# A change to a kernel

A Trainium2 kernel in raw Bass. Each change is traced through the code before it is run; then its result is given, and at the end why.

## The inputs

From the reference program:

~~~python
kernel_name = 'mk_cond_seq_d2_seqx_r4_11c476'
~~~

The reference program's inputs, by name, type and shape:

~~~text
x: float32 [64, 64, 256]
cond_1024: float32 [64, 256]
mask_BxSxSx11_ik0: int32 [64, 64, 64, 11]
L0_cond_W_self: float32 [256, 512]
L0_cond_b_self: float32 [256]
L0_cond_w_bias: float32 [11]
L0_cond_b_bias: float32 []
L0_cond_Wq: float32 [2, 256, 256]
L0_cond_bq: float32 [2, 256]
L0_cond_Wk: float32 [2, 256, 256]
L0_cond_bk: float32 [2, 256]
L0_cond_Wout: float32 [2, 16, 16, 256]
L0_cond_bout: float32 [2, 256]
L1_cond_Wqkv: float32 [256, 768]
L1_cond_bqkv: float32 [768]
L1_cond_Wproj: float32 [256, 256]
L1_cond_bproj: float32 [256]
L1_cond_W1: float32 [256, 1024]
L1_cond_b1: float32 [1024]
L1_cond_W2: float32 [1024, 256]
L1_cond_b2: float32 [256]
L1_cond_Wt: float32 [256, 1536]
L1_cond_bt: float32 [1536]
L1_cond_g1: float32 [256]
L1_cond_be1: float32 [256]
L1_cond_g2: float32 [256]
L1_cond_be2: float32 [256]
~~~

## The kernel

This version passes the check below. Parts that the changes do not touch are left out, as marked.

~~~python
from contextlib import ExitStack
import numpy as np
import concourse.bass as bass
import concourse.mybir as mybir
F32 = mybir.dt.float32
I32 = mybir.dt.int32
ALU = mybir.AluOpType
ACT = mybir.ActivationFunctionType
AX = mybir.AxisListType
NB = 64
N = 64
T = NB * N
M = 20
L = 11
GB = 4
GT = GB * N
NG = NB // GB
NEG = -9000000000000000.0
EPS = 1e-05
VEC = {}
_at = 0
for _name, _w in (("bself", 2), ("bq0", 2), ("bq1", 2), ("bk0", 2), ("bk1", 2), ("bo0", 2), ("bo1", 2),
                  ("bqkv", 6), ("bproj", 2), ("b1", 8), ("b2", 2), ("bt", 12),
                  ("g1", 2), ("be1", 2), ("g2", 2), ("be2", 2), ("wb", 11), ("bb", 1)):
    VEC[_name] = (_at, _at + _w)
    _at += _w
NV = _at
# ... lines 28 to 34 stand in the diff
    def __init__(self, sem):
        self.sem, self.count, self.ops, self.seen = sem, 0, [], {}
    def wait(self, tokens):
        for sem, value in tokens:
            if self.seen.get(id(sem), 0) < value:
                self.seen[id(sem)] = value
                self.ops.append(lambda e, sem=sem, value=value: e.wait_ge(sem, value))
    def do(self, fn, *after, signal=True):
        for tokens in after:
            self.wait(tokens if isinstance(tokens, list) else [tokens])
        if not signal:
            self.ops.append(fn)
            return None
        self.count += 1
        self.ops.append(lambda e: fn(e).then_inc(self.sem, 1))
        return (self.sem, self.count)
# ... lines 51 to 53 left out
class Dma:
    def __init__(self, sem):
        self.sem, self.count = sem, 0
    def start(self, queue, out, in_, *after):
        for tokens in after:
            queue.wait(tokens if isinstance(tokens, list) else [tokens])
        self.count += 16
        queue.ops.append(lambda e: e.dma_start(out, in_).then_inc(self.sem, 16))
        return (self.sem, self.count)
def build(nc, xT, adj, condT, wS, wL0, wT, wA, wM1, wM2, vecs, ident_in, tmpl_in, own_in, outT):
    scratch = nc.dram_tensor("vw_scratch", [NG, MP, 2 * GB * 256], F32)
    scratch = scratch.ap() if hasattr(scratch, "ap") else scratch
    ctx = ExitStack()
    with ctx:
        def sb(name, shape, dt=F32):
            return ctx.enter_context(nc.sbuf_tensor(name, shape, dt))
        def sem(name):
            return ctx.enter_context(nc.semaphore(name))
        PS = ctx.enter_context(nc.psum_tensor("PS", [128, 8, 512], F32))
        pe, dve, act, pool, sp = (Queue(sem(n)) for n in ("s_pe", "s_dve", "s_act", "s_pool", "s_sp"))
        vec = sb("vec", [128, NV])
        ident = sb("ident", [128, 128])
# ... lines 76 to 86 stand in the diff
        mA1 = sb("mA1", [128, 2, 64])
        mB1 = sb("mB1", [128, 2, 64])
        mA2 = sb("mA2", [128, 2, 64])
        mB2 = sb("mB2", [128, 2, 64])
        qb = sb("qb", [128, 2, 64])
# ... lines 92 to 183 stand in the diff
        turn = [0]
        def bank():
            turn[0] = (turn[0] + 1) % 8
            return turn[0]
        wt_sb = view(X[:, :, :].rearrange("p c t -> p (c t)")[:, 5120:8192], (2, 1536))
        def v(name, c=0, w=1):
            a = VEC[name][0] + c
            return vec[:, a:a + w]
        def spread(ap, n):
            return ap.unsqueeze(len(ap.shape)).to_broadcast([*ap.shape, n])
        def mm(out, lhsT, rhs, start, stop, *after, signal=False):
            return pe.do(lambda e: e.matmul(out, lhsT, rhs, start=start, stop=stop), *after, signal=signal)
        def tr(out, in_, *after, signal=False):
            return pe.do(lambda e: e.transpose(out, in_, ident[:, :]), *after, signal=signal)
        def tt(q, out, a, b, op, *after):
            return q.do(lambda e: e.tensor_tensor(out, a, b, op), *after)
        def stt(out, a, scalar, b, op0, op1, *after):
            return dve.do(lambda e: e.scalar_tensor_tensor(out=out, in0=a, scalar=scalar, in1=b, op0=op0, op1=op1),
                          *after)
        def ts(out, a, s1, s2, op0, op1, *after):
            if s2 is None:
                return dve.do(lambda e: e.tensor_scalar(out, a, s1, None, op0), *after)
            return dve.do(lambda e: e.tensor_scalar(out, a, s1, s2, op0, op1), *after)
        def reduce(out, a, op, *after):
            return dve.do(lambda e: e.tensor_reduce(out, a, AX.X, op), *after)
        def func(out, a, f, *after, **kw):
            return act.do(lambda e: e.activation(out, a, f, **kw), *after)
        def zero(q, ap, *after):
            return q.do(lambda e: e.memset(ap, 0.0), *after)
        def dense(k, weights, acts, *after, n=GT):
            for c in range(2):
                for j in range(2):
                    a = mm(PS[:, k, c * n:(c + 1) * n], weights(j, c), acts(j), j == 0, j == 1, bank_free[k], *after,
                           signal=(c == 1 and j == 1))
# ... lines 218 to 245 stand in the diff
        k = bank()
        a = dense(k, lambda j, c: wSx[:, 2 + j, c * 128:(c + 1) * 128], lambda j: cT[:, j, :], t_s, t_c, n=64)
        t_qb = dve.do(lambda e, k=k: e.tensor_copy(qb[:, :, :], PS[:, k, 0:128].rearrange("p (c b) -> p c b", c=2)), a)
        bank_free[k] = [t_qb]
        a = func(cE[:, :, :], cT[:, :, :], ACT.Exp, t_c, scale=-1.0)
        a = ts(cE[:, :, :], cE[:, :, :], 1.0, None, ALU.add, None, a)
        a = dve.do(lambda e: e.reciprocal(cE[:, :, :], cE[:, :, :]), a)
        t_silu = tt(dve, cE[:, :, :], cE[:, :, :], cT[:, :, :], ALU.mult, a)
        t_tp, t_ab = [], []
        def modulation():
            for h in range(2):
                k = bank()
                for c in range(6):
                    for j in range(2):
                        m = 6 * h + c
                        a = mm(PS[:, k, c * 64:(c + 1) * 64], wt_sb[:, j, m * 128:(m + 1) * 128], cE[:, j, :],
                               j == 0, j == 1, t_silu, t_wt, bank_free[k], signal=(c == 5 and j == 1))
                r = tt(dve, TP[:, 6 * h:6 * h + 6, :], PS[:, k, 0:384].rearrange("p (c b) -> p c b", c=6),
                       spread(v("bt", 6 * h, 6), 64), ALU.add, a)
                bank_free[k] = [r]
                t_tp.append(r)
            for A, B, g, be, sh in ((mA1, mB1, "g1", "be1", 0), (mA2, mB2, "g2", "be2", 6)):
                a = ts(TP[:, sh + 2:sh + 4, :], TP[:, sh + 2:sh + 4, :], 1.0, None, ALU.add, None, t_tp)
# ... lines 269 to 412 stand in the diff
                a = tr(PS[:, k, c * 128:(c + 1) * 128], X[:, c, lo:lo + 128], t_in, bank_free[k], signal=(c == 1))
            x = PS[:, k, 0:256]
            b = dve.do(lambda e: e.bn_stats(w.st[:, :], x), a)
# ... lines 416 to 422 stand in the diff
            for c in range(2):
                a = tr(PS[:, k, c * 128:(c + 1) * 128], w.xn[:, c * 128:(c + 1) * 128], b, bank_free[k], signal=(c == 1))
# ... lines 425 to 460 stand in the diff
            for c in range(2):
                t_q1 = func(s.q1[:, c, :], PS[:, k, c * GT:(c + 1) * GT], ACT.Identity, a, prev,
                            bias=bqs[:, 4 + c:5 + c], scale=0.25)
            bank_free[k] = [t_q1]
            yield
            t_v1 = []
            for i in range(2):
                k = bank()
                for j in range(2):
                    a = mm(PS[:, k, 0:256], s.h[:, j, i * 128:(i + 1) * 128], wQ[:, j, 512:768], j == 0, j == 1,
                           bank_free[k], signal=(j == 1))
                for b in range(2):
# ... lines 473 to 535 stand in the diff
                b = stt(s.y[:, c, :].rearrange("p (b n) -> p b n", n=N),
                        PS[:, k, c * GT:(c + 1) * GT].rearrange("p (b n) -> p b n", n=N), v(bias, c),
# ... lines 538 to 549 stand in the diff
                for c in range(2):
                    t_g2 = func(s.g[:, m + c, :], PS[:, k, c * GT:(c + 1) * GT], ACT.Gelu, a, prev, bias=v("b1", m + c))
                bank_free[k] = [t_g2]
                yield
            k = bank()
            for c in range(2):
# ... lines 556 to 588 stand in the diff
        def _(e):
            sp.run(e)
        @block.tensor
        def _(e):
            pe.run(e)
        @block.vector
        def _(e):
            dve.run(e)
        @block.scalar
        def _(e):
            act.run(e)
        @block.gpsimd
        def _(e):
            pool.run(e)
def kernel(**inputs):
# ... lines 604 to 611 left out
    adj = a["mask_BxSxSx11_ik0"]
# ... lines 613 to 615 left out
    wL0 = np.concatenate([Wq[0].T, Wq[1].T, Wk[0].T, Wk[1].T, Wo[0].reshape(256, 256).T, Wo[1].reshape(256, 256).T],
# ... lines 617 to 625 left out
    for c, (h0, h1) in enumerate(HEADS):
# ... lines 627 to 629 left out
    own = np.ascontiguousarray(np.repeat(tmpl[:, 0, 0, 16::17], 16, axis=1))
# ... lines 631 to 644 left out
~~~

## The check

Each version is built for the chip and then run in the instruction-level simulator with its race detector on. The run must end, and the outputs must be finite and agree with the reference within bounds. A version can fail by a data race, a semaphore race, a deadlock, NaN or inf, wrong values, a read of memory that it has not written, or a refusal by the build. The simulator fills memory that was never written with NaN and refuses most reads of bytes that still belong to an earlier tile.

## Change 1, to the kernel above

~~~diff
--- before.py
+++ after.py
@@ -28,7 +28,6 @@
 BLK = (0, 120, 200)
 HEADS = ((0, 6), (6, 12), (12, 16))
 ROW0 = (0, 0, 40)
-LEAD = 8
 MP = 24
 WIN = 96
 class Queue:
@@ -76,11 +75,8 @@
         ones = sb("ones", [128, 128])
         own = sb("own", [128, 256])
         half = sb("half", [128, 1])
-        wSx = sb("wSx", [128, 4, 256])
-        wG = sb("wG", [128, 2, 1536])
+        wU = sb("wU", [128, 4096])
         wQ = sb("wQ", [128, 2, 1024])
-        wm1 = sb("wm1", [128, 2, 1024])
-        wm2 = sb("wm2", [128, 8, 256])
         cT = sb("cT", [128, 2, 64])
         cE = sb("cE", [128, 2, 64])
         TP = sb("TP", [128, 12, 64])
@@ -92,92 +88,88 @@
         bqs = sb("bqs", [128, 6])
         bo = sb("bo", [128, 2])
         X = sb("X", [128, 2, T])
-        class Lane:
-            pass
-        class Carve:
-            def __init__(self, U):
-                self.U, self.at = U, 0
-            def __call__(self, *shape, p=128):
-                n = int(np.prod(shape))
-                ap = self.U[0:p, self.at:self.at + n]
-                self.at += n
-                return view(ap, shape)
         def view(ap, shape):
             names = "abcd"[:len(shape)]
             if len(shape) == 1:
                 return ap
             return ap.rearrange(f"p ({' '.join(names)}) -> p {' '.join(names)}", **dict(zip(names, shape)))
-        class Tile:
+        class Carve:
+            def __init__(self, U, at, end):
+                self.U, self.at, self.end = U, at, end
+            def __call__(self, *shape, p=128):
+                n = int(np.prod(shape))
+                assert self.at + n <= self.end
+                ap = self.U[0:p, self.at:self.at + n]
+                self.at += n
+                return view(ap, shape)
+        wSx = view(wU[:, 0:1024], (4, 256))
+        wG = view(wU[:, 1024:4096], (2, 1536))
+        wm1 = view(wU[:, 0:2048], (2, 1024))
+        wm2 = view(wU[:, 2048:4096], (8, 256))
+        class Buf:
             pass
-        USIZE = 13536
-        lanes = []
-        for i in range(2):
-            s = Lane()
-            U = sb(f"U{i}", [128, USIZE])
-            s.U = U
-            part = Carve(U)
+        SET, SIDE, TILE0, TILE1 = 6784, 1904, 1936, 2304
+        U = sb("U", [128, 3 * SET + 2 * SIDE + 2048 + 4 * TILE0])
+        sets, side, tile0, tile1, norm = ([Buf() for _ in range(n)] for n in (3, 2, 4, 4, 2))
+        for i, s in enumerate(sets):
+            part = Carve(U, i * SET, (i + 1) * SET)
             s.x = part(2, GT)
             s.sf = part(2, GT)
             s.Q0 = part(2, 2, GT)
             s.Kd0 = part(4, GB, 160)
             s.Vd0 = part(2, GB, 272)
-            s.Kr = part(4, 80)
-            s.Vw = part(2 * GB, 256, p=120)
-            s.t0 = [Tile(), Tile()]
-            for w in s.t0:
-                w.t = part(2, 328)
-                w.tmp = view(w.t.rearrange("p a b -> p (a b)")[:, 0:440], (40, L))
-                w.PT = part(2, 384)
-                w.o = part(2, 256)
-                w.ad = w.o.rearrange("p a b -> p (a b)")[:, 0:440].bitcast(I32)
-                w.u = part(2, 128)
-            flat = [w.PT.rearrange("p a b -> p (a b)")[:, 0:512] for w in s.t0]
-            s.nzq = view(flat[0], (2, GT))
-            s.Vr = flat[1][0:96, :]
-            s.kv = view(s.t0[0].u.rearrange("p a b -> p (a b)")[:, 0:2 * GB * MP], (2, GB, MP))
-            assert part.at <= USIZE
-            part = Carve(U)
+            part = Carve(U, i * SET, (i + 1) * SET)
             s.h = part(2, GT)
             s.q1 = part(2, GT)
             s.y = s.q1
             s.k1 = part(2, GT)
+            s.oT = s.k1
             s.Kd1 = part(2, GB, 512)
             s.Vd1w = part(GB * 272 + 64)
             s.Vd1 = view(s.Vd1w[:, 0:GB * 272], (GB, 8, 34))
-            s.oT = part(2, GT)
-            s.t1 = [Tile(), Tile()]
-            for w in s.t1:
-                w.xn = part(256)
-                w.o = w.xn
-                w.E = part(2, 512)
-                w.PT = part(8, 128)
-                w.md = view(w.PT.rearrange("p a b -> p (a b)")[:, 0:256], (2, 128))
-            assert part.at <= USIZE
             s.g = view(s.Kd1.rearrange("p a b c -> p (a b c)")[:, 0:8 * GT], (8, GT))
-            for j in range(2):
-                for w in (s.t0[j], s.t1[j]):
-                    w.bias = w.mx = w.rec = w.st = w.mv = w.rs = None
-                w = s.t0[j]
-                w.vb = sb(f"vb{i}{j}", [128, 40])
-                w.cd = sb(f"cd{i}{j}", [128, 40])
-                w.bias = sb(f"bias{i}{j}", [128, 40])
-                w.mx = sb(f"mx{i}{j}", [128, 2, 16])
-                w.rec = sb(f"rec{i}{j}", [128, 2, 16])
-                z = s.t1[j]
-                z.mx, z.rec = w.mx, w.rec
-                z.st = sb(f"st{i}{j}", [128, 6])
-                z.mv = sb(f"mv{i}{j}", [128, 2])
-                z.rs = sb(f"rs{i}{j}", [128, 1])
-            s.d_x = Dma(sem(f"d_x{i}"))
-            s.d_ad = Dma(sem(f"d_ad{i}"))
-            s.d_tm = Dma(sem(f"d_tm{i}"))
-            s.d_kd0 = Dma(sem(f"d_kd0{i}"))
-            s.d_vr = Dma(sem(f"d_vr{i}"))
-            s.d_vd = Dma(sem(f"d_vd{i}"))
-            s.d_kd1 = Dma(sem(f"d_kd1{i}"))
-            s.d_out = Dma(sem(f"d_out{i}"))
-            s.free = {}
-            lanes.append(s)
+            s.bias = [sb(f"bias{i}{j}", [128, 40]) for j in range(2)]
+            for n in ("d_x", "d_tm", "d_kd0", "d_vd", "d_kd1", "d_out"):
+                s.__dict__[n] = Dma(sem(n + str(i)))
+        at = 3 * SET
+        for i, w in enumerate(side):
+            part = Carve(U, at, at + SIDE)
+            at += SIDE
+            w.Kr = part(4, 80)
+            nz = part(512)
+            w.nzq = view(nz, (2, GT))
+            w.tmp = view(nz[:, 0:440], (40, L))
+            w.Vr = nz[0:96, :]
+            w.kv = part(2, GB, MP)
+            w.ad = part(2, 440).bitcast(I32)
+            w.d_ad, w.d_vr = Dma(sem(f"d_ad{i}")), Dma(sem(f"d_vr{i}"))
+            w.vb = sb(f"vb{i}", [128, 40])
+            w.cd = sb(f"cd{i}", [128, 40])
+        Vw = Carve(U, at, at + 2048)(GB, 2, 256, p=120)
+        at += 2048
+        for w in tile0:
+            part = Carve(U, at, at + TILE0)
+            at += TILE0
+            w.t = part(2, 328)
+            w.PT = part(2, 384)
+            w.o = part(2, 256)
+            w.u = view(w.o[:, 1, :], (2, 128))
+        for i, w in enumerate(norm):
+            part = Carve(U, 3 * SET, 3 * SET + SIDE)
+            part.at += i * 512
+            w.xn = part(256)
+            w.md = part(2, 128)
+            w.st = sb(f"st{i}", [128, 6])
+            w.mv = sb(f"mv{i}", [128, 2])
+            w.rs = sb(f"rs{i}", [128, 1])
+            w.free = []
+        for i, w in enumerate(tile1):
+            part = Carve(U, 3 * SET + SIDE + i * TILE1, U.shape[1])
+            w.o = part(256)
+            w.E = part(2, 512)
+            w.PT = part(8, 128)
+            w.mx = tile0[i].mx = sb(f"mx{i}", [128, 2, 16])
+            w.rec = tile0[i].rec = sb(f"rec{i}", [128, 2, 16])
         d_vec, d_c, d_s, d_id, d_g, d_t, d_q, d_m1, d_m2, d_own = (
             Dma(sem(n)) for n in ("d_vec", "d_c", "d_s", "d_id", "d_g", "d_t", "d_q", "d_m1", "d_m2", "d_own"))
         bank_free = [[] for _ in range(8)]
@@ -218,28 +210,28 @@
             return a
         t_vec = d_vec.start(sp, vec[:, :], vecs)
         t_c = d_c.start(sp, cT[:, :, :], condT.rearrange("(c p) b -> p c b", p=128))
-        t_s = d_s.start(sp, wSx[:, :, :], wS)
-        t_x, t_ad, t_x1, t_x2 = {}, {}, {}, {}
-        def load(g, *after):
-            s = lanes[g % 2]
-            t_x[g] = s.d_x.start(sp, s.x, xT.rearrange("(c p) t -> p c t", p=128)[:, :, g * GT:(g + 1) * GT], *after)
-            for i in range(2):
-                lo = g * GT + 128 * i
-                t_ad[g] = s.d_ad.start(sp, s.t0[i].ad, adj[lo:lo + 128, :], *after)
+        t_s = d_s.start(sp, wSx, wS)
+        t_x, t_ad, t_x1, t_x2, t_x3 = {}, {}, {}, {}, {}
+        def load(g):
+            s, w = sets[g % 3], side[g % 2]
+            t_x[g] = s.d_x.start(sp, s.x, xT.rearrange("(c p) t -> p c t", p=128)[:, :, g * GT:(g + 1) * GT],
+                                 t_x1.get(g - 3, []))
+            t_ad[g] = w.d_ad.start(sp, w.ad, adj.rearrange("(i p) c -> p i c", p=128)[:, 2 * g:2 * g + 2, :],
+                                   t_bias.get(g - 2, []))
+        t_bias = {}
         load(0)
-        t_g = d_g.start(sp, wG[:, :, :], wL0)
+        t_g = d_g.start(sp, wG, wL0)
         t_id = d_id.start(sp, ident[:, :], ident_in)
-        t_tm = [s.d_tm.start(sp, s.Vd0, tmpl_in) for s in lanes[:1]]
+        t_tm = [s.d_tm.start(sp, s.Vd0, tmpl_in) for s in sets[:1]]
+        t_own = d_own.start(sp, own[:, :], own_in)
         load(1)
         t_wt = d_t.start(sp, wt_sb, wT)
-        t_tm += [s.d_tm.start(sp, s.Vd0, tmpl_in) for s in lanes[1:]]
-        t_own = d_own.start(sp, own[:, :], own_in)
+        t_tm += [s.d_tm.start(sp, s.Vd0, tmpl_in) for s in sets[1:]]
         t_q = d_q.start(sp, wQ[:, :, :], wA)
-        t_m = [d_m1.start(sp, wm1[:, :, :], wM1), d_m2.start(sp, wm2[:, :, :], wM2)]
         t_half = pool.do(lambda e: e.memset(half[:, :], -0.5))
         t_ones = pool.do(lambda e: e.memset(ones[:, :], 1.0))
-        t_zero0 = [zero(dve, w.t[:, 1, 320:328]) for s in lanes for w in s.t0]
-        t_zero0 = t_zero0[-1:] + [zero(pool, s.Kd0) for s in lanes]
+        t_zero0 = [zero(pool if i < 2 else dve, s.Kd0) for i, s in enumerate(sets)]
+        t_pad = [zero(dve, w.t[:, :, 320:328]) for w in tile0][-1]
         t_bqs = [ts(bqs[:, 0:4], v("bq0", 0, 4), 0.25, None, ALU.mult, None, t_vec),
                  ts(bqs[:, 4:6], v("bqkv", 0, 2), 0.25, None, ALU.mult, None),
                  tt(dve, bo[:, :], v("bo0", 0, 2), v("bo1", 0, 2), ALU.add)]
@@ -269,144 +261,148 @@
                 t_ab.append(tt(dve, A[:, :, :], TP[:, sh + 2:sh + 4, :], spread(v(g, 0, 2), 64), ALU.mult, a))
                 b = tt(dve, B[:, :, :], TP[:, sh + 2:sh + 4, :], spread(v(be, 0, 2), 64), ALU.mult, a)
                 t_ab.append(tt(dve, B[:, :, :], B[:, :, :], TP[:, sh:sh + 2, :], ALU.add, b))
-        def both(*its):
-            its = list(its)
-            while its:
-                for it in list(its):
-                    if next(it, StopIteration) is StopIteration:
-                        its.remove(it)
-                yield
-        def graph(g):
-            s = lanes[g % 2]
-            prev = t_x1.get(g - 2, [])
+        ready0, ready1, ready2, t_side = {}, {}, {}, {}
+        def prepare0(g):
+            s, w = sets[g % 3], side[g % 2]
+            prev = t_x1.get(g - 3, [])
             bat = slice(g * GB, (g + 1) * GB)
+            if g + 1 < NG and g:
+                load(g + 1)
             k1, k2 = bank(), bank()
             for j in range(2):
                 a = mm(PS[:, k1, 0:GT], ones[:, :], s.x[:, j, :], j == 0, j == 1, t_x[g], t_ones, bank_free[k1],
                        signal=(j == 1))
             b = dense(k2, lambda j, c: wSx[:, j, c * 128:(c + 1) * 128], lambda j: s.x[:, j, :], t_s)
             nodes = PS[:, k1, 0:GT].rearrange("p (b n) -> p b n", n=N)
-            z = [stt(s.nzq[:, c, :].rearrange("p (b n) -> p b n", n=N), nodes, 0.0, spread(qb[:, c, bat], N),
-                     ALU.not_equal, ALU.mult, a, t_qb, prev) for c in range(2)]
+            z = [stt(w.nzq[:, c, :].rearrange("p (b n) -> p b n", n=N), nodes, 0.0, spread(qb[:, c, bat], N),
+                     ALU.not_equal, ALU.mult, a, t_qb, t_side.get(g - 2, [])) for c in range(2)]
             bank_free[k1] = [z[1]]
-            t_sf = [stt(s.sf[:, c, :], PS[:, k2, c * GT:(c + 1) * GT], v("bself", c), s.nzq[:, c, :], ALU.add, ALU.add,
-                        b, z[c]) for c in range(2)]
+            t_sf = [stt(s.sf[:, c, :], PS[:, k2, c * GT:(c + 1) * GT], v("bself", c), w.nzq[:, c, :], ALU.add, ALU.add,
+                        b, z[c], prev) for c in range(2)]
             bank_free[k2] = [t_sf[1]]
             t_kv = pool.do(lambda e: e.tensor_copy(
-                s.kv, s.sf.rearrange("p c (b n) -> p c b n", n=N)[:, :, :, 0:MP]), t_sf)
-            t_bias = []
-            for w in s.t0:
-                av = w.ad.rearrange("p (m l) -> p m l", l=L)
+                w.kv, s.sf.rearrange("p c (b n) -> p c b n", n=N)[:, :, :, 0:MP]), t_sf, t_side.get(g - 2, []))
+            if g == 0:
+                modulation()
+            t_bias[g] = []
+            for i in range(2):
+                av = w.ad[:, i, :].rearrange("p (m l) -> p m l", l=L)
                 wb = v("wb", 0, L).unsqueeze(1).to_broadcast([128, 40, L])
-                a = tt(dve, w.tmp, av, wb, ALU.mult, t_ad[g])
+                a = tt(dve, w.tmp, av, wb, ALU.mult, t_ad[g], t_sf)
                 b = reduce(w.vb[:, :], w.tmp, ALU.add, a)
                 a = reduce(w.cd[:, :], av, ALU.add)
                 a = ts(w.cd[:, :], w.cd[:, :], 0.0, NEG, ALU.is_le, ALU.mult, a)
-                t_bias.append(stt(w.bias[:, :], w.vb[:, :], v("bb"), w.cd[:, :], ALU.add, ALU.add, a, b))
-            yield
-            kv = [s.kv[:, j, :, :].rearrange("p b m -> p (b m)") for j in range(2)]
+                t_bias[g].append(stt(s.bias[i][:, :], w.vb[:, :], v("bb"), w.cd[:, :], ALU.add, ALU.add, a, b, prev))
+            yield
+            kv = [w.kv[:, j, :, :].rearrange("p b m -> p (b m)") for j in range(2)]
             k = bank()
             for dc in range(4):
                 for j in range(2):
                     a = mm(PS[:, k, dc * 96:(dc + 1) * 96], wG[:, j, 512 + dc * 128:512 + (dc + 1) * 128], kv[j],
                            j == 0, j == 1, t_kv, t_g, bank_free[k], signal=(dc == 3 and j == 1))
-            t_kr = tt(dve, s.Kr.rearrange("p c (b m) -> p c b m", m=M),
+            t_kr = tt(dve, w.Kr.rearrange("p c (b m) -> p c b m", m=M),
                       PS[:, k, 0:384].rearrange("p (c b m) -> p c b m", c=4, m=MP)[:, :, :, 0:M],
-                      spread(spread(v("bk0", 0, 4), GB), M), ALU.add, a)
+                      spread(spread(v("bk0", 0, 4), GB), M), ALU.add, a, t_side.get(g - 2, []))
             bank_free[k] = [t_kr]
+            k = bank()
+            for j in range(2):
+                a = mm(PS[0:96, k, :], kv[j], wG[:, j, 1024:1536], j == 0, j == 1, bank_free[k], signal=(j == 1))
+            a = func(w.Vr, PS[0:96, k, :], ACT.Copy, a, t_bias[g])
+            bank_free[k] = [a]
+            t_vr = w.d_vr.start(sp, scratch[g].rearrange("m (b e) -> b m e", b=GB), w.Vr, a)
             for h in range(8):
                 t_kd0 = s.d_kd0.start(
                     sp, s.Kd0[16 * h:16 * h + 16, :, :, 20 * h:20 * h + 20].rearrange("p c b m -> p (c b) m"),
-                    s.Kr[16 * h:16 * h + 16, :, :].rearrange("p c (b m) -> p (c b) m", m=M), t_kr, t_zero0, prev)
-            k = bank()
-            for j in range(2):
-                a = mm(PS[0:96, k, :], kv[j], wG[:, j, 1024:1536], j == 0, j == 1, bank_free[k], signal=(j == 1))
-            a = func(s.Vr, PS[0:96, k, :], ACT.Copy, a)
-            bank_free[k] = [a]
-            for b in range(GB):
-                t_vr = s.d_vr.start(sp, scratch[g].rearrange("m (d b e) -> m d b e", d=2, b=GB)[:, :, b, :],
-                                    s.Vr[MP * b:MP * b + MP, :].rearrange("r (d e) -> r d e", d=2), a)
-            t_vw = s.d_vd.start(sp, s.Vw.rearrange("r b e -> r (b e)"),
-                                scratch[g, 0:M, :].unsqueeze(0).to_broadcast([6, M, 2 * GB * 256]), t_vr, prev)
+                    w.Kr[16 * h:16 * h + 16, :, :].rearrange("p c (b m) -> p (c b) m", m=M), t_kr, t_zero0, prev)
+            t_vw = s.d_vd.start(sp, Vw.rearrange("r b d e -> r (b d e)"),
+                                scratch[g, 0:M, :].unsqueeze(0).to_broadcast([6, M, 2 * GB * 256]), t_vr,
+                                *[r[1] for r in [ready0.get(g - 1)] if r])
+            t_side[g] = [t_kd0, t_vr]
+            yield
+            t_q0 = []
+            for d in range(2):
+                k = bank()
+                a = dense(k, lambda j, c: wG[:, j, d * 256 + c * 128:d * 256 + (c + 1) * 128], lambda j: s.sf[:, j, :],
+                          t_sf)
+                for c in range(2):
+                    r = func(s.Q0[:, d, c, :], PS[:, k, c * GT:(c + 1) * GT], ACT.Identity, a, t_bqs, prev,
+                             bias=bqs[:, 2 * d + c:2 * d + c + 1], scale=0.25)
+                bank_free[k] = [r]
+                t_q0.append(r)
+                yield
+            yield
             t_vd = []
             for d in range(2):
                 t_vd.append(tt(dve if d else pool, s.Vd0[0:120, d, :, :].rearrange("p b (h e) -> p b h e", e=17)[:, :, :, 0:16],
-                               s.Vw[:, d * GB:(d + 1) * GB, :].rearrange("p b (h e) -> p b h e", e=16),
+                               Vw[:, :, d, :].rearrange("p b (h e) -> p b h e", e=16),
                                own[0:120, :].rearrange("p (h e) -> p h e", e=16).unsqueeze(1).to_broadcast([120, GB, 16, 16]),
                                ALU.mult, t_vw, t_tm, t_own, prev))
-            yield
-            t_q0 = []
+            if g == NG - 1:
+                t_m.extend([d_m1.start(sp, wm1, wM1, t_q0, t_vr, t_kr), d_m2.start(sp, wm2, wM2)])
+            ready0[g] = (t_q0, t_vd, t_kd0)
+            yield
+        t_m = []
+        def attend0(g, i):
+            s, w = sets[g % 3], tile0[2 * (g % 2) + i]
+            prev = t_x1.get(g - 2, [])
+            t_q0, t_vd, t_kd0 = ready0[g]
+            t_p = []
             for d in range(2):
                 k = bank()
-                a = dense(k, lambda j, c: wG[:, j, d * 256 + c * 128:d * 256 + (c + 1) * 128], lambda j: s.sf[:, j, :],
-                          t_sf)
                 for c in range(2):
-                    r = func(s.Q0[:, d, c, :], PS[:, k, c * GT:(c + 1) * GT], ACT.Identity, a, t_bqs,
-                             bias=bqs[:, 2 * d + c:2 * d + c + 1], scale=0.25)
+                    for b in range(2):
+                        a = mm(PS[64 * b:64 * b + 64, k, c * 160:(c + 1) * 160],
+                               s.Q0[:, d, c, (2 * i + b) * N:(2 * i + b + 1) * N], s.Kd0[:, 2 * d + c, 2 * i + b, :],
+                               True, True, t_q0[d], t_kd0, bank_free[k], signal=(c == 1 and b == 1))
+                t3 = w.t[:, d, 0:320].rearrange("p (h m) -> p h m", m=M)
+                a = tt(dve, t3, PS[:, k, 0:320].rearrange("p (h m) -> p h m", m=M),
+                       s.bias[i][:, d * M:(d + 1) * M].unsqueeze(1).to_broadcast([128, 16, M]), ALU.add, a, t_bias[g][i],
+                       prev)
+                bank_free[k] = [a]
+                b = reduce(w.mx[:, d, :], t3, ALU.max, a)
+                a = tt(pool, t3, t3, spread(w.mx[:, d, :], M), ALU.subtract, b)
+                t_p.append(func(w.t[:, d, 0:320], w.t[:, d, 0:320], ACT.Exp, a))
+                yield
+            t_pt = []
+            for d in range(2):
+                k = bank()
+                for c in range(3):
+                    a = tr(PS[:, k, c * 128:(c + 1) * 128], w.t[:, d, BLK[c]:BLK[c] + 128], t_p[d], t_id, t_pad,
+                           bank_free[k], signal=(c == 2))
+                t_pt.append(func(w.PT[:, d, :], PS[:, k, 0:384], ACT.Copy, a, prev))
+                bank_free[k] = [t_pt[d]]
+            yield
+            t_o = []
+            for d in range(2):
+                k = bank()
+                for c, (h0, h1) in enumerate(HEADS):
+                    lo, hi = 17 * h0, 17 * h1
+                    for b in range(2):
+                        a = mm(PS[64 * b:64 * b + 64, k, lo:hi], w.PT[:, d, c * 128 + 64 * b:c * 128 + 64 * b + 64],
+                               s.Vd0[:, d, 2 * i + b, lo:hi], True, True, t_pt[d], t_vd, bank_free[k],
+                               signal=(c == 2 and b == 1))
+                acc = PS[:, k, 0:272].rearrange("p (h e) -> p h e", e=17)
+                b = dve.do(lambda e, acc=acc, d=d: e.reciprocal(w.rec[:, d, :], acc[:, :, 16]), a)
+                r = tt(dve, w.o[:, d, :].rearrange("p (h e) -> p h e", e=16), acc[:, :, 0:16],
+                       spread(w.rec[:, d, :], 16), ALU.mult, b, prev)
                 bank_free[k] = [r]
-                t_q0.append(r)
-                yield
-            def attend(i):
-                w = s.t0[i]
-                t_p = []
-                for d in range(2):
-                    k = bank()
-                    for c in range(2):
-                        for b in range(2):
-                            a = mm(PS[64 * b:64 * b + 64, k, c * 160:(c + 1) * 160],
-                                   s.Q0[:, d, c, (2 * i + b) * N:(2 * i + b + 1) * N], s.Kd0[:, 2 * d + c, 2 * i + b, :],
-                                   True, True, t_q0[d], t_kd0, bank_free[k], signal=(c == 1 and b == 1))
-                    t3 = w.t[:, d, 0:320].rearrange("p (h m) -> p h m", m=M)
-                    a = tt(dve, t3, PS[:, k, 0:320].rearrange("p (h m) -> p h m", m=M),
-                           w.bias[:, d * M:(d + 1) * M].unsqueeze(1).to_broadcast([128, 16, M]), ALU.add, a, t_bias[i])
-                    bank_free[k] = [a]
-                    b = reduce(w.mx[:, d, :], t3, ALU.max, a)
-                    a = tt(pool, t3, t3, spread(w.mx[:, d, :], M), ALU.subtract, b)
-                    t_p.append(func(w.t[:, d, 0:320], w.t[:, d, 0:320], ACT.Exp, a, t_zero0))
-                    yield
-                t_pt = []
-                for d in range(2):
-                    k = bank()
-                    for c in range(3):
-                        a = tr(PS[:, k, c * 128:(c + 1) * 128], w.t[:, d, BLK[c]:BLK[c] + 128], t_p[d], t_id,
-                               bank_free[k], signal=(c == 2))
-                    t_pt.append(func(w.PT[:, d, :], PS[:, k, 0:384], ACT.Copy, a, t_vr))
-                    bank_free[k] = [t_pt[d]]
-                yield
-                t_o = []
-                for d in range(2):
-                    k = bank()
-                    for c, (h0, h1) in enumerate(HEADS):
-                        lo, hi = 17 * h0, 17 * h1
-                        for b in range(2):
-                            a = mm(PS[64 * b:64 * b + 64, k, lo:hi], w.PT[:, d, c * 128 + 64 * b:c * 128 + 64 * b + 64],
-                                   s.Vd0[:, d, 2 * i + b, lo:hi], True, True, t_pt[d], t_vd, bank_free[k],
-                                   signal=(c == 2 and b == 1))
-                    acc = PS[:, k, 0:272].rearrange("p (h e) -> p h e", e=17)
-                    b = dve.do(lambda e, acc=acc, d=d: e.reciprocal(w.rec[:, d, :], acc[:, :, 16]), a)
-                    r = tt(dve, w.o[:, d, :].rearrange("p (h e) -> p h e", e=16), acc[:, :, 0:16],
-                           spread(w.rec[:, d, :], 16), ALU.mult, b)
-                    bank_free[k] = [r]
-                    t_o.append(r)
-                a = tt(pool, w.o[:, 0, :], w.o[:, 0, :], w.o[:, 1, :], ALU.add, t_o)
-                yield
-                k = bank()
-                for c in range(2):
-                    b = tr(PS[:, k, c * 128:(c + 1) * 128], w.o[:, 0, c * 128:(c + 1) * 128], a, bank_free[k],
-                           signal=(c == 1))
-                ti = slice(i * 128, (i + 1) * 128)
-                a = tt(dve, w.u, PS[:, k, 0:256].rearrange("p (c t) -> p c t", c=2), s.sf[:, :, ti], ALU.add, b)
-                bank_free[k] = [a]
-                for c in range(2):
-                    r = func(w.u[:, c, :], w.u[:, c, :], ACT.Relu, a, t_bqs, bias=bo[:, c:c + 1])
-                lo = g * GT + i * 128
-                t_x1.setdefault(g, []).append(tt(pool, X[:, :, lo:lo + 128], w.u, s.x[:, :, ti], ALU.add, r, t_tp))
-                yield
-            yield from both(attend(0), attend(1))
-            if g + 2 < NG:
-                load(g + 2, t_x1[g])
+                t_o.append(r)
+            a = tt(pool, w.o[:, 0, :], w.o[:, 0, :], w.o[:, 1, :], ALU.add, t_o)
+            yield
+            k = bank()
+            for c in range(2):
+                b = tr(PS[:, k, c * 128:(c + 1) * 128], w.o[:, 0, c * 128:(c + 1) * 128], a, bank_free[k],
+                       signal=(c == 1))
+            ti = slice(i * 128, (i + 1) * 128)
+            a = tt(dve, w.u, PS[:, k, 0:256].rearrange("p (c t) -> p c t", c=2), s.sf[:, :, ti], ALU.add, b)
+            bank_free[k] = [a]
+            for c in range(2):
+                r = func(w.u[:, c, :], w.u[:, c, :], ACT.Relu, a, t_bqs, bias=bo[:, c:c + 1])
+            lo = g * GT + i * 128
+            t_x1.setdefault(g, []).append(tt(pool, X[:, :, lo:lo + 128], w.u, s.x[:, :, ti], ALU.add, r, t_tp))
+            yield
         def layernorm(s, g, i, t_in, A, B, t_h, *after):
-            w = s.t1[i]
+            w = norm[i]
             lo = g * GT + i * 128
             k = bank()
             for c in range(2):
@@ -416,7 +412,7 @@
             b = dve.do(lambda e: e.bn_aggr(w.mv[:, :], w.st[:, :]), b)
             b = ts(w.mv[:, 1:2], w.mv[:, 1:2], EPS, None, ALU.add, None, b)
             b = tt(pool, w.rs[:, :], w.mv[:, 1:2], half[:, :], ALU.pow, b, t_half)
-            b = ts(w.xn, x, w.mv[:, 0:1], w.rs[:, 0:1], ALU.subtract, ALU.mult, b, *after)
+            b = ts(w.xn, x, w.mv[:, 0:1], w.rs[:, 0:1], ALU.subtract, ALU.mult, b, w.free, *after)
             bank_free[k] = [b]
             yield
             k = bank()
@@ -425,36 +421,35 @@
             b0 = g * GB + 2 * i
             md = w.md.rearrange("p c (b n) -> p c b n", b=2)
             a = tt(dve, md, PS[:, k, 0:256].rearrange("p (c b n) -> p c b n", c=2, b=2), spread(A[:, :, b0:b0 + 2], N),
-                   ALU.mult, a, t_ab, *after)
+                   ALU.mult, a, t_ab, w.free, *after)
             bank_free[k] = [a]
             t_h.append(tt(pool, s.h[:, :, i * 128:(i + 1) * 128].rearrange("p c (b n) -> p c b n", b=2), md,
                           spread(B[:, :, b0:b0 + 2], N), ALU.add, a, t_ab, *after))
-            yield
-        def clear(l):
-            s = lanes[l]
-            done = [t for g in range(NG - 2, NG) for t in t_x1[g]]
-            for c in range(2):
-                for b in range(GB):
-                    zero(pool if c else dve, s.Kd1[:, c, b, :], done)
-            z = zero(dve, s.Vd1w)
-            dve.do(lambda e: e.memset(s.Vd1[0:64, :, :, 16:17], 1.0), z)
-            t = dve.do(lambda e: e.memset(s.Vd1[64:128, :, :, 33:34], 1.0), z)
-            s.t_zero1 = [t, (pool.sem, pool.count)]
-        def selfatt(g):
-            s = lanes[g % 2]
-            if g < 2:
-                clear(g)
-            prev = t_x2.get(g - 2, [])
+            w.free = [t_h[-1]]
+            yield
+        def prepare1(g):
+            s = sets[(g + 1) % 3]
+            prev = t_x2.get(g - 3, [])
+            if g < 3:
+                prev = t_x1[NG - 3 + g]
+                for c in range(2):
+                    zero(pool if c else dve, s.Kd1[:, c, :, :], prev)
+                z = zero(dve, s.Vd1w)
+                dve.do(lambda e: e.memset(s.Vd1[0:64, :, :, 16:17], 1.0), z)
+                t = dve.do(lambda e: e.memset(s.Vd1[64:128, :, :, 33:34], 1.0), z)
+                prev = prev + [t, (pool.sem, pool.count)]
             t_h = []
-            yield from both(*[layernorm(s, g, i, t_x1[g][i], mA1, mB1, t_h, prev, s.t_zero1) for i in range(2)])
+            yield from both(*[layernorm(s, g, i, [t_x1[g][i]], mA1, mB1, t_h, prev, t_side[NG - 2], t_bias[NG - 2])
+                              for i in range(2)])
             k = bank()
             a = dense(k, lambda j, c: wQ[:, j, 256 + c * 128:256 + (c + 1) * 128], lambda j: s.h[:, j, :], t_h, t_q)
-            a = tt(dve, s.k1, PS[:, k, :].rearrange("p (c t) -> p c t", c=2), spread(v("bqkv", 2, 2), GT), ALU.add, a)
+            a = tt(dve, s.k1, PS[:, k, :].rearrange("p (c t) -> p c t", c=2), spread(v("bqkv", 2, 2), GT), ALU.add, a,
+                   prev)
             bank_free[k] = [a]
             for h in range(8):
                 t_kd1 = s.d_kd1.start(
                     sp, s.Kd1[16 * h:16 * h + 16, :, :, 64 * h:64 * h + 64].rearrange("p c b k -> p (c b) k"),
-                    s.k1[16 * h:16 * h + 16, :, :].rearrange("p c (b k) -> p (c b) k", k=N), a, prev, s.t_zero1)
+                    s.k1[16 * h:16 * h + 16, :, :].rearrange("p c (b k) -> p (c b) k", k=N), a, prev)
             yield
             k = bank()
             a = dense(k, lambda j, c: wQ[:, j, c * 128:(c + 1) * 128], lambda j: s.h[:, j, :])
@@ -473,63 +468,68 @@
                     for eo in range(2):
                         r = func(s.Vd1[64 * eo:64 * eo + 64, 2 * i + b, :, 17 * eo:17 * eo + 16],
                                  PS[64 * b:64 * b + 64, k, 0:256].rearrange("p (h o e) -> p h o e", o=2, e=16)[:, :, eo, :],
-                                 ACT.Copy, a, prev, s.t_zero1)
+                                 ACT.Copy, a, prev)
                 bank_free[k] = [r]
                 t_v1.append(r)
                 yield
-            t_oT = []
-            def attend(i):
-                w = s.t1[i]
-                t_e = []
-                for c in range(2):
-                    k = bank()
-                    for b in range(2):
-                        a = mm(PS[64 * b:64 * b + 64, k, :], s.q1[:, c, (2 * i + b) * N:(2 * i + b + 1) * N],
-                               s.Kd1[:, c, 2 * i + b, :], True, True, t_q1, t_kd1, bank_free[k], signal=(b == 1))
-                    S = PS[:, k, :].rearrange("p (h k) -> p h k", k=N)
-                    mx = w.mx[:, 0, 8 * c:8 * c + 8]
-                    b = reduce(mx, S, ALU.max, a)
-                    a = tt(dve, w.E[:, c, :].rearrange("p (h k) -> p h k", k=N), S, spread(mx, N), ALU.subtract, b, prev)
-                    bank_free[k] = [a]
-                    t_e.append(func(w.E[:, c, :], w.E[:, c, :], ACT.Exp, a))
+            ready1[g] = (t_q1, t_v1, t_kd1)
+        t_oT = {}
+        def attend1(g, i):
+            s, w = sets[(g + 1) % 3], tile1[2 * (g % 2) + i]
+            prev = t_x2.get(g - 2, t_x1[NG - 2] + t_x1[NG - 1])
+            t_q1, t_v1, t_kd1 = ready1[g]
+            t_e = []
+            for c in range(2):
+                k = bank()
+                for b in range(2):
+                    a = mm(PS[64 * b:64 * b + 64, k, :], s.q1[:, c, (2 * i + b) * N:(2 * i + b + 1) * N],
+                           s.Kd1[:, c, 2 * i + b, :], True, True, t_q1, t_kd1, bank_free[k], signal=(b == 1))
+                S = PS[:, k, :].rearrange("p (h k) -> p h k", k=N)
+                mx = w.mx[:, 0, 8 * c:8 * c + 8]
+                b = reduce(mx, S, ALU.max, a, prev)
+                a = tt(dve, w.E[:, c, :].rearrange("p (h k) -> p h k", k=N), S, spread(mx, N), ALU.subtract, b, prev)
+                bank_free[k] = [a]
+                t_e.append(func(w.E[:, c, :], w.E[:, c, :], ACT.Exp, a))
+                yield
+            t_pt = []
+            for c in range(2):
+                k = bank()
+                for p in range(4):
+                    a = tr(PS[:, k, p * 128:(p + 1) * 128], w.E[:, c, p * 128:(p + 1) * 128], t_e[c], bank_free[k],
+                           signal=(p == 3))
+                t_pt.append(func(w.PT[:, 4 * c:4 * c + 4, :], PS[:, k, :].rearrange("p (j t) -> p j t", t=128),
+                                 ACT.Copy, a, prev))
+                bank_free[k] = [t_pt[c]]
+                yield
+            k = bank()
+            for p in range(8):
+                for b in range(2):
+                    lo = 272 * (2 * i + b) + 34 * p
+                    a = mm(PS[64 * b:64 * b + 64, k, 34 * p:34 * p + WIN], w.PT[:, p, 64 * b:64 * b + 64],
+                           s.Vd1w[:, lo:lo + WIN], True, True, t_pt, t_v1, bank_free[k],
+                           signal=(p == 7 and b == 1))
+            acc = PS[:, k, 0:272].rearrange("p (h e) -> p h e", e=17)
+            b = dve.do(lambda e, acc=acc: e.reciprocal(w.rec[:, 0, :], acc[:, :, 16]), a)
+            b = tt(dve, w.o.rearrange("p (h e) -> p h e", e=16), acc[:, :, 0:16], spread(w.rec[:, 0, :], 16),
+                   ALU.mult, b, prev)
+            bank_free[k] = [b]
+            yield
+            k = bank()
+            for c in range(2):
+                a = tr(PS[:, k, c * 128:(c + 1) * 128], w.o[:, c * 128:(c + 1) * 128], b, bank_free[k],
+                       signal=(c == 1))
+            r = tt(dve, s.oT[:, :, i * 128:(i + 1) * 128], PS[:, k, 0:256].rearrange("p (c t) -> p c t", c=2),
+                   spread(v("bqkv", 4, 2), 128), ALU.add, a)
+            bank_free[k] = [r]
+            t_oT.setdefault(g, []).append(r)
+            yield
+            if i == 1:
+                while len(t_oT[g]) < 2:
                     yield
-                t_pt = []
-                for c in range(2):
-                    k = bank()
-                    for p in range(4):
-                        a = tr(PS[:, k, p * 128:(p + 1) * 128], w.E[:, c, p * 128:(p + 1) * 128], t_e[c], bank_free[k],
-                               signal=(p == 3))
-                    t_pt.append(func(w.PT[:, 4 * c:4 * c + 4, :], PS[:, k, :].rearrange("p (j t) -> p j t", t=128),
-                                     ACT.Copy, a))
-                    bank_free[k] = [t_pt[c]]
-                    yield
-                k = bank()
-                for p in range(8):
-                    for b in range(2):
-                        lo = 272 * (2 * i + b) + 34 * p
-                        a = mm(PS[64 * b:64 * b + 64, k, 34 * p:34 * p + WIN], w.PT[:, p, 64 * b:64 * b + 64],
-                               s.Vd1w[:, lo:lo + WIN], True, True, t_pt, t_v1, bank_free[k],
-                               signal=(p == 7 and b == 1))
-                acc = PS[:, k, 0:272].rearrange("p (h e) -> p h e", e=17)
-                b = dve.do(lambda e, acc=acc: e.reciprocal(w.rec[:, 0, :], acc[:, :, 16]), a)
-                b = tt(dve, w.o.rearrange("p (h e) -> p h e", e=16), acc[:, :, 0:16], spread(w.rec[:, 0, :], 16),
-                       ALU.mult, b)
-                bank_free[k] = [b]
-                yield
-                k = bank()
-                for c in range(2):
-                    a = tr(PS[:, k, c * 128:(c + 1) * 128], w.o[:, c * 128:(c + 1) * 128], b, bank_free[k],
-                           signal=(c == 1))
-                r = tt(dve, s.oT[:, :, i * 128:(i + 1) * 128], PS[:, k, 0:256].rearrange("p (c t) -> p c t", c=2),
-                       spread(v("bqkv", 4, 2), 128), ALU.add, a, prev)
-                bank_free[k] = [r]
-                t_oT.append(r)
-                yield
-            yield from both(attend(0), attend(1))
-            k = bank()
-            a = dense(k, lambda j, c: wQ[:, j, 768 + c * 128:768 + (c + 1) * 128], lambda j: s.oT[:, j, :], t_oT)
-            t_x2[g] = [gated(s, g, k, a, "bproj", 4, t_x1[g])]
-            yield
+                k = bank()
+                a = dense(k, lambda j, c: wQ[:, j, 768 + c * 128:768 + (c + 1) * 128], lambda j: s.oT[:, j, :], t_oT[g])
+                t_x2[g] = [gated(s, g, k, a, "bproj", 4, t_x1[g])]
+                yield
         def gated(s, g, k, a, bias, at, *after):
             tok = slice(g * GT, (g + 1) * GT)
             for c in range(2):
@@ -538,12 +538,15 @@
                         spread(TP[:, at + c, g * GB:(g + 1) * GB], N), ALU.add, ALU.mult, a, t_tp, *after)
             bank_free[k] = [b]
             return tt(pool, X[:, :, tok], X[:, :, tok], s.y, ALU.add, b, *after)
-        t_x3 = {}
-        def mlp(g):
-            s = lanes[g % 2]
-            prev = t_x3.get(g - 2, t_x2[NG - 2] + t_x2[NG - 1])
+        def prepare2(g):
+            s = sets[(g + 2) % 3]
+            prev = t_x3[g - 3] if g >= 3 else t_x2[NG - 3 + g]
             t_h = []
             yield from both(*[layernorm(s, g, i, t_x2[g], mA2, mB2, t_h, prev) for i in range(2)])
+            ready2[g] = (t_h, prev)
+        def mlp(g):
+            s = sets[(g + 2) % 3]
+            t_h, prev = ready2[g]
             for m in range(0, 8, 2):
                 k = bank()
                 a = dense(k, lambda j, c: wm1[:, j, (m + c) * 128:(m + c + 1) * 128], lambda j: s.h[:, j, :], t_h, t_m)
@@ -556,33 +559,38 @@
                 for j in range(8):
                     a = mm(PS[:, k, c * GT:(c + 1) * GT], wm2[:, j, c * 128:(c + 1) * 128], s.g[:, j, :],
                            j == 0, j == 7, t_g2, bank_free[k], signal=(c == 1 and j == 7))
+                if c == 0:
+                    yield
             t_x3[g] = [gated(s, g, k, a, "b2", 10, prev)]
             tok = slice(g * GT, (g + 1) * GT)
             s.t_out = s.d_out.start(sp, outT.rearrange("(c p) t -> p c t", p=128)[:, :, tok], X[:, :, tok], t_x3[g])
             yield
-        def first(it):
-            next(it)
-            yield
-            modulation()
-            yield from it
-        def lane(l):
-            for phase in (graph, selfatt, mlp):
-                for g in range(l, NG, 2):
-                    if phase is graph and g == 0:
-                        yield from first(graph(0))
-                    else:
-                        yield from phase(g)
-                while len({graph: t_x1, selfatt: t_x2}.get(phase, range(NG))) < NG:
+        def both(*its):
+            its = list(its)
+            while its:
+                for it in list(its):
+                    if next(it, StopIteration) is StopIteration:
+                        its.remove(it)
+                yield
+        def stream(items, begin, part):
+            for it in items:
+                while not begin(*it):
                     yield
-                if phase is graph:
-                    while len(t_x1[NG - 1]) < 2:
-                        yield
-        ahead = lane(0)
-        for _ in range(LEAD):
-            next(ahead)
-        for _ in both(ahead, lane(1)):
+                yield from part(*it)
+        def left(g):
+            return g < 0 or len(t_x1.get(g, [])) == 2
+        groups = [(g,) for g in range(NG)]
+        streams = [stream(groups, lambda g: left(g - 3), prepare0)]
+        streams += [stream([(g, i) for g in range(r, NG, 2)], lambda g, i: g in ready0, attend0)
+                    for r in range(2) for i in range(2)]
+        streams += [stream(groups, lambda g: left(NG - 3 + g) if g < 3 else g - 3 in t_x2, prepare1)]
+        streams += [stream([(g, i) for g in range(r, NG, 2)], lambda g, i: g in ready1 and left(NG - 2) and left(NG - 1),
+                           attend1) for r in range(2) for i in range(2)]
+        streams += [stream(groups, lambda g: NG - 3 + g in t_x2 if g < 3 else g - 3 in t_x3, prepare2)]
+        streams += [stream([(g,) for g in range(r, NG, 2)], lambda g: g in ready2, mlp) for r in range(2)]
+        for _ in both(*streams):
             pass
-        for s in lanes:
+        for s in sets:
             sp.wait([s.t_out])
         block = ctx.enter_context(nc.Block())
         @block.sync
~~~

### Trace

1. The diff in order.
- `LEAD` goes. `wSx`/`wG` and `wm1`/`wm2` become overlapping views of `wU` [128, 4096].
- Two `U{i}` become one `U`: three sets, two sides, one `Vw`, four `tile0`, four `tile1` overlays, two `norm` overlays.
- Loads: `x` per set g%3, `ad` per side g%2, one `ad` DMA per group.
- `graph` becomes `prepare0` + `attend0`. The scratch layout is now (b d e), and one DMA writes it.
- `layernorm` uses `norm[i]` with `w.free`.
- `selfatt` becomes `prepare1` + `attend1`; `oT` aliases `k1`.
- `mlp` gets `prepare2` and a yield between its two output halves.
- `lane` becomes a round-robin of 13 streams.

2. Space. `U` is 20352 + 3808 + 2048 + 7744 = 33952 words, 135808 B. `X` 32768, `wU` 16384 and `wQ` 8192 bring it to 193152 B. The small tensors in the printed lines add about 11.7 KB, giving near 204.9 KB (204844 B). The Trainium skill gives about 208 KiB usable, 212992 B, so roughly 8 KB remain. The parts sum exactly: set 512+512+1024+2560+2176 = 6784, second view 512·3+4096+1152 = 6784, side 320+512+192+880 = 1904, `tile1` end 22256+9216 = 31472. It fits.

3. Scratch. `w.Vr` row is 24b+m and its 512 columns are (d e). The destination `m (b e) -> b m e` has e = 512, so flat orders match. The read side is `Vw` (b d e), used as `Vw[:, :, d, :]`. Differing ranks with equal element counts already occur in the `Vw` broadcast load. Values agree.

4. Single `Vw`: does group g overwrite it while g-1 is multiplying? The DMA waits `ready0.get(g-1)[1]`, both `t_vd` tokens, and one stream runs all `prepare0`, so the entry exists. Ordered.

5. Side buffers. `nzq` (g) waits `t_side[g-2]` = kd0 and vr. `tmp` waits `t_sf`; `Vr` waits `t_bias[g]`. For i = 1, the wait on `b` before the first `stt` already finished the `tmp` reduce. `kv` readers are covered by kd0 (through `t_kr`) and vr. `ad` waits `t_bias[g-2]`.

6. Is `load(g+1)` made before `t_x1[g-2]` is traced, leaving an empty wait? Count rounds. `prepare0` has 6 yields, so it starts at round 6g+1 and sets `ready0[g]` at 6g+6. `attend0` starts there and appends `t_x1[g]` on its fifth step, round 6g+10. For g = 2, `load(3)` at round 13 needs `t_x1[0]` from round 10. In general 6g-2 precedes 6g+1, so the list is complete.

7. Weights. `wm1`'s DMA waits `t_q0, t_vr, t_kr` of group 15, later in PE order than the last `wSx` read, and covering the `wG` reads. `wm2` follows those waits on the same queue. `t_m` is filled before any `mlp`. Closed.

8. Set reuse. Group 13+g of phase 0 sits in set (13+g)%3 = (g+1)%3, which `prepare1(g)` takes for g < 3 with `prev = t_x1[13+g]`. Phase 2: set (g+2)%3 equals (14+g)%3 of phase 1 group 13+g, waited through `t_x2[13+g]`. `tile1` defaults to `t_x1[14] + t_x1[15]`, covering side 1, `Vw` and `tile0`. The norm overlay waits `t_side[14]` (set in round 86, before 88) and `t_bias[14]`.

9. `mlp` holds bank k across a yield. Can eight `bank()` calls fall in between? Outside `prepare1`, one round gives at most 4 (attend1) + 2 (prepare2) + 1 (other mlp) = 7. The first hold is at round 199, when `prepare1` has no bank left to take in round 200 (step 10). The held bank does not recur.

10. Phase 1 timing. `prepare1`: three rounds in `both` (two layernorm steps, one removal round), then four more yields, so step 8 sets `ready1` and the next group starts in that round. It starts at 88 (`left(13)`), hence at 88+7g: group 14 at 186, group 15 at 193. The gates hold: `left(14)` at 94 before 95, `left(15)` at 100 before 102, and `t_x2[g-3]` later. `attend1(g)` starts at 95+7g for g ≥ 1 and its i = 1 stream writes `t_x2[g]` on step 7, round 101+7g. So `t_x2[13]` appears at round 192.

11. `prepare2(0)` begins when 13 is in `t_x2`. Its stream comes after the attend1 streams in the round, so its first layernorm step runs at round 192. Its second runs at 193. `prepare1(15)` first steps at 193, and its stream comes earlier in the list. Both use `w = norm[i]`. Does `w.free` separate them?

12. `w.free = [t_h[-1]]` is set only in the second step. Trace for norm[0]:
- Round 192, `prepare2(0)` step 1: DVE writes `w.xn` (token b), waiting on the `w.free` left by `prepare1(14)`.
- Round 193, `prepare1(15)` step 1: DVE writes `w.xn` again, still waiting only on that old `w.free`.
- Round 193, `prepare2(0)` step 2: PE transposes `w.xn`, waiting on its own older b and `bank_free[k]`.

13. Could another wait order the PE read and the second DVE write? The write is queued on DVE before any instruction depending on that PE read, and waits only its own chain: X transposes, stats, pool power, `prev`. So read-before-write is not enforced. For write-before-read, PE would need a DVE token at or past the write, directly or through another engine's token. Round 193 takes banks for `prepare1(15)` (2), `attend1(14)` (2), then `prepare2(0)` (2); banks eight turns back carry tokens from earlier rounds. `attend1(14)` waits `t_q1`, `t_kd1` and such older banks. None reaches it. PE and DVE are separate engines; the Trainium skill's overview says they synchronise only through semaphores. The 128 × 256 buffer is thus read and rewritten with nothing between, for both i.

14. Weighing. Layout, space, set rotation and weight overlay close. The `norm` collision between `prepare1(15)` and `prepare2(0)` follows from the fixed build-time interleave, so it is present on every run. Depending on timing the transposed data may be group 0's or group 15's, but the unordered pair should be reported first. Forecast: a data race on `w.xn` late in phase 1.

Verdict before the run: it fails with a data race (chance of passing: 7 in 100).

### Result

The version failed with a data race.

~~~text
RaceCondition: Single-core race (core 0)
WRITE(U) without proper synchronization with prior op READ(U) which is PE instruction #2517, but this WRITE is only synchronized with PE instructions through #2510.
Prior Instruction I-3861 :  PE Matmult wait:S[s_act]>=535 out=[dt.float32@PS_set:[[4096, 128], [1, 128]]] in=[dt.float32@ident_set:[[128, 128], [1, 128]], dt.float32@U_set+20352:[[33952, 128], [1, 128]]] start_tensor_calc=True stop_tensor_calc=True is_transpose=True tile_size=(128, 128) tile_position=(0, 0) 
Current Instruction I-6767 : DVE TensorScalarPtr wait:S[s_pool]>=244 out=[dt.float32@U_set+20352:[[33952, 128], [1, 256]]] in=[dt.float32@PS_set+2048:[[4096, 128], [1, 256]], dt.float32@mv0_set:[[2, 128], [1, 1]], dt.float32@rs0_set:[[1, 128], [1, 1]]] op0=AluOpType.subtract reverse0=False op1=AluOpType.mult reverse1=False apply_transpose=False is_tensor_scalar_addr=False is_scalar_tensor_tensor=False is_tensor_tensor_scan=False negate_second_output=False  update:S[s_dve]++1
Prior Instruction Traceback:
  File
~~~

## Trying a fix

Steps 11 to 13 found this. U+20352 is `norm[0].xn`; s_pool 244 is the `rs` power of `prepare1(15)`, s_act 535 the last `Vd1` copy of group 14, so PE #2517 is a transpose of `prepare2(0)`. The two streams need separate norm buffers.

~~~diff
--- before.py
+++ after.py
@@ -111,5 +111,5 @@
         SET, SIDE, TILE0, TILE1 = 6784, 1904, 1936, 2304
         U = sb("U", [128, 3 * SET + 2 * SIDE + 2048 + 4 * TILE0])
-        sets, side, tile0, tile1, norm = ([Buf() for _ in range(n)] for n in (3, 2, 4, 4, 2))
+        sets, side, tile0, tile1, norm = ([Buf() for _ in range(n)] for n in (3, 2, 4, 4, 4))
         for i, s in enumerate(sets):
             part = Carve(U, i * SET, (i + 1) * SET)
@@ -156,6 +156,6 @@
             w.u = view(w.o[:, 1, :], (2, 128))
         for i, w in enumerate(norm):
-            part = Carve(U, 3 * SET, 3 * SET + SIDE)
-            part.at += i * 512
+            at = 3 * SET + i * 512 if i < 2 else U.shape[1] - (4 - i) * 512
+            part = Carve(U, at, at + 512)
             w.xn = part(256)
             w.md = part(2, 128)
@@ -403,5 +403,5 @@
             yield
         def layernorm(s, g, i, t_in, A, B, t_h, *after):
-            w = norm[i]
+            w = norm[i if A is mA1 else 2 + i]
             lo = g * GT + i * 128
             k = bank()
~~~

Each norm buffer now has one stream, whose second step sets `w.free` before its next first step. The new pair takes words 32928 to 33952, above the `tile1` end at 31472 and inside `tile0[3]`, whose last uses DVE has awaited through `t_x1[15]` in `attend1`. Only three small tensors per buffer are added, against about 8 KB spare. The interleave is unchanged, and at most five bank calls fall within the `mlp` hold. The risk is an unseen fault in the last phase. Chance of passing: 87 in 100.

The patched version passed the check.

The run confirms that `norm` buffers separate for `prepare1` and `prepare2` remove the race, and that nothing behind it fails the check; the patched version was not run on a chip. This cures the fault: the two streams no longer share `xn`, `md`, `st`, `mv` or `rs`. The overlap of the phases stays. The price is three more small tensors for each of two buffers, and 1024 words of `tile0[3]` in use again.

## Why change 1 failed

The deciding rule, from the Trainium skill's overview, is that engines are ordered only by semaphores. Before the change each lane had its own `s.t1[i]`, and one lane traced its phases in sequence. The first `mlp` of a lane also passed `t_x2[NG - 2] + t_x2[NG - 1]` to `layernorm` as `prev`, so its write of `w.xn` came after all of that lane's self-attention. In the failing version no wait orders the transpose of `prepare2(0)` against the write of `prepare1(15)`, so a chip could transpose the wrong group's normalised rows (not run).

The trace in hindsight. The forecast was right, and by the true cause. Steps 10 to 13 decided it. The result bears out step 13: no bank token orders the pair, since the write is synchronised only through PE #2510. The patched version keeps the interleave of the streams and passes, so no second fault showed behind the first.

To carry over. When phases that shared a lane become independent streams, list every scratch buffer used by two streams, and check that each stream's write is ordered after the other's last read, by a release token recorded before the write is traced or by some other wait. Trace the rounds where one phase's last groups meet the next phase's first.
